# Gated cross-attention, then six windowed-attention layers with GELU-gated feed-forward

A Trainium2 kernel in raw Bass, and a series of changes to it. Each change is traced through the code, then its result is given.

The kernel first applies a gated cross-attention to four batches and keeps the tokens, channel-major, in `stream`. It then works through 24 turns, one per layer and batch, each of 16 slots (u, s); each of the four compute engines walks the same slots and takes pipeline steps at fixed lags behind the projection, so that scores come at lag 8, output matmuls at lag 10 and `keep_o` copies into `attn_T` at lag 11. The feed-forward part of a turn follows one and two turns later and passes all its matmul results through one PSUM bank, `PS_FF`. Many buffers are two deep, and counting semaphores order all work between engines as well as dependent steps on the vector engine. The tensor, vector, scalar and GPSIMD engines compute, while the sync queue loads the weights of the next layer.

## The inputs

The reference program's inputs, by name, type and shape:

~~~text
x: float32 [4, 512, 128]
ctx_2048: float32 [4, 32, 256]
mask_BxS2_ik0: int32 [4, 32]
g_xattn: float32 [1]
g_ffn: float32 [1]
L0_xattn_b: float32 [1]
L0_ffn_Wqkv: float32 [6, 128, 3072]
L0_ffn_q_scale: float32 [6, 64]
L0_ffn_k_scale: float32 [6, 64]
L0_ffn_Wo: float32 [6, 1024, 128]
L0_ffn_ln_g: float32 [6, 128]
L0_ffn_ln_b: float32 [6, 128]
L0_ffn_W1: float32 [6, 128, 682]
L0_ffn_b1: float32 [6, 682]
L0_ffn_W2: float32 [6, 341, 128]
L0_ffn_b2: float32 [6, 128]
~~~

## The kernel

This version passes the check below. Parts that the changes do not touch are left out, as marked.

~~~python
from contextlib import ExitStack
import numpy as np
import concourse.bass as bass
from concourse import mybir
F32 = mybir.dt.float32
BF16 = mybir.dt.bfloat16
I32 = mybir.dt.int32
ALU = mybir.AluOpType
ACT = mybir.ActivationFunctionType
AX = mybir.AxisListType.X
P = 128
BATCHES, TOKENS, DIM = 4, 512, 128
DEPTH, HEADS, DHEAD, WINDOW = 6, 16, 64, 32
HALF = DHEAD // 2
INNER = HEADS * DHEAD
HIDDEN = int(DIM * 4 * 2 / 3)
QK_SCALE = 8.0
NORM_FLOOR = 1e-12
LN_EPS = 1e-5
BLOCKS = TOKENS // P
SLOTS = 4
PAIRS = HEADS // 2
QT = 64
KT = QT + WINDOW
TURNS = DEPTH * BATCHES
PER_TURN = BLOCKS * SLOTS
HID_PARTS = (114, 114, 113)
HID_MAX = 114
MASKED = -float(2 ** 100)
XHEADS, XKEYS = 8, 32
XDEPTH = DIM // XHEADS
XSCALE = float(XDEPTH) ** -0.5
C_IDENT = 0
C_BAND = C_IDENT + P
C_HEADK = C_BAND + 2 * KT
C_HEADV = C_HEADK + XHEADS
C_COS_Q = C_HEADV + 2 * P
C_SIN_Q = C_COS_Q + BLOCKS * DHEAD
C_COS_K = C_SIN_Q + BLOCKS * DHEAD
C_SIN_K = C_COS_K + BLOCKS * DHEAD
C_END = C_SIN_K + BLOCKS * DHEAD
def shape_constants():
# ... lines 43 to 61 left out
    for at_cos, at_sin, s in ((C_COS_Q, C_SIN_Q, scale), (C_COS_K, C_SIN_K, 1.0 / scale)):
        cos = np.tile(np.cos(freqs) * s, 2)
        sin = np.tile(np.sin(freqs) * s, 2) * sign
# ... lines 65 to 67 left out
def build(nc, x, ctx_mem, mask, g_xattn, g_ffn, xb, wqkv, q_scale, k_scale, wo, ln_g, ln_b, w1, b1, w2, b2,
          consts, out):
    ctx = ExitStack()
    with ctx:
        def sb(name, shape, dt=F32):
            return ctx.enter_context(nc.sbuf_tensor(name, shape, dt))
        def sem(name):
            return ctx.enter_context(nc.semaphore(name))
# ... lines 76 to 119 left out
        ps = ctx.enter_context(nc.psum_tensor("ps", [P, 8, 512], F32))
        PS_V, PS_QKT, PS_S, PS_PT, PS_O, PS_FF = 2, 3, 4, 5, 6, 7
# ... lines 122 to 142 left out
        ff_norm_ready, gate_kept, gelu_ready, hidden_ready, stream_ready = (
            sem(n) for n in ("ff_norm_ready", "gate_kept", "gelu_ready", "hidden_ready", "stream_ready"))
        def after(eng, s, value):
            if not isinstance(value, int) or value > 0:
                eng.wait_ge(s, value)
        def turns(eng, slot):
            def turn(it, nominal):
                for u in range(BLOCKS):
                    for s in range(SLOTS):
                        slot(it, nominal, u, s)
            turn(0, 0)
            turn(1, 1)
            with eng.Fori(2, TURNS - 1) as it:
                turn(it, 2)
            for last in range(TURNS - 1, TURNS + 3):
                turn(last, last)
        def in_body(nominal, u, s, lag):
            return 0 <= PER_TURN * nominal + SLOTS * u + s - lag < PER_TURN * TURNS
        def ff_turn(it, nominal, lag):
            return it - lag if 0 <= nominal - lag < TURNS else None
        def pick(tensor, index):
            if isinstance(index, int):
                return tensor[:, index, :]
            return tensor[:, bass.ds(index, 1), :].rearrange("p a n -> p (a n)")
        spare = attn_T[:, :, :].rearrange("p j t -> p (j t)")
        places = iter(np.cumsum([0, 512, 512, 128, 128, 1024, 1024]).tolist())
        def part(at, count, n):
            return spare[:, at:at + count * n].rearrange("p (a n) -> p a n", n=n)
        ctx_k = part(next(places), BATCHES, DIM)[0:XKEYS]
# ... lines 172 to 186 left out
        def keep_q(copy, side, cs, cu):
            src = ps[side * QT:(side + 1) * QT, PS_QKT, :].rearrange("p (j t q) -> p j t q", j=4, t=2)
            dst = q_diag[side * QT:(side + 1) * QT, cu % 2, :, 4 * cs:4 * cs + 4, side * QT:(side + 1) * QT]
            return copy(dst.rearrange("p t j q -> p j t q"), src)
        def keep_o(eng, copy, side, u, s):
            g = (SLOTS * u + s - 11) % PER_TURN
            tile, half = g // 2, g % 2
            src = ps[side * QT:(side + 1) * QT, PS_O, :].rearrange("p (j x q) -> p j x q", j=4, x=2)[:, :, side, :]
            return copy(attn_T[side * QT:(side + 1) * QT, 4 * half:4 * half + 4, QT * tile:QT * (tile + 1)], src)
        block = ctx.enter_context(nc.Block())
        FF_LOADS = 16 * (1 + 3 * len(HID_PARTS) + 3)
        @block.sync
        def _(sp):
# ... lines 200 to 207 left out
            for dst, src in ((xbias[:, :], xb), (gates[:, 0:1], g_xattn), (gates[:, 1:2], g_ffn)):
                sp.dma_start(dst, src.rearrange("(o n) -> o n", o=1).to_broadcast([P, 1])).then_inc(small_in, 16)
            for n, src in ((0, q_scale), (2, k_scale)):
                s3 = src.rearrange("(o l) d -> o l d", o=1)
                sp.dma_start(head_scales[:, n, :, :], s3.to_broadcast([P, DEPTH, DHEAD])).then_inc(scales_in, 16)
                for h in range(2):
                    sp.dma_start(head_scales[:, n + 1, :, h * HALF:(h + 1) * HALF],
                                 s3[:, :, (1 - h) * HALF:(2 - h) * HALF].to_broadcast([P, DEPTH, HALF])
                                 ).then_inc(scales_in, 16)
            def load_wqkv(place, row):
                sp.dma_start(pick(wqkv_sb, place), rows(wqkv, row, DIM)).then_inc(wqkv_in, 16)
            def rows(t, at, n):
                return t[at:at + n, :] if isinstance(at, int) else t[bass.ds(at, n), :]
            def load_wo(layer):
                sp.dma_start(wo_sb[:, :, :], rows(wo, layer * INNER, INNER).rearrange("(j p) c -> p j c", p=P)
                             ).then_inc(wo_in, 16)
            def load_ff(layer):
                sp.dma_start(w1_sb[:, :], rows(w1, layer * DIM, DIM)).then_inc(ff_w_in, 16)
                at = 0
                for j, m in enumerate(HID_PARTS):
                    sp.dma_start(w2_sb[0:m, j, :], rows(w2, layer * HIDDEN + at, m)).then_inc(ff_w_in, 16)
                    for part in range(2):
                        sp.dma_start(b1_sb[0:m, part, j:j + 1], rows(b1, layer * 2 * HIDDEN + part * HIDDEN + at, m)
                                     ).then_inc(ff_w_in, 16)
                    at += m
                for dst, src in ((ln_g_sb, ln_g), (ln_b_sb, ln_b), (b2_sb, b2)):
                    sp.dma_start(dst[:, :], rows(src, layer * DIM, DIM)).then_inc(ff_w_in, 16)
# ... lines 235 to 239 left out
            def next_layer(layer, wqkv_too):
                sp.wait_ge(wo_ready, BATCHES * layer)
                load_wo(layer)
                sp.wait_ge(w2_ready, BATCHES * layer)
                sp.wait_ge(stream_ready, BATCHES * layer)
                load_ff(layer)
                if wqkv_too:
                    sp.wait_ge(proj_ready, PER_TURN * BATCHES * layer)
                    sp.wait_ge(v_ready, PER_TURN * BATCHES * layer)
                    sp.wait_ge(wqkv_in, 16 * (layer + 1))
                    load_wqkv((layer + 1) % 2, (layer + 1) * DIM)
# ... lines 251 to 258 left out
        H_DVE, H_ACT, H_PE = 29, 3, 5
        @block.gpsimd
        def _(pool):
# ... lines 262 to 269 left out
            def tables(turn):
                for n, at in enumerate((C_COS_Q, C_SIN_Q, C_COS_K, C_SIN_K)):
                    base = const[:, at:at + BLOCKS * DHEAD].rearrange("p (o u d) -> p o u d", o=1, d=DHEAD)
                    if isinstance(turn, int):
                        dst = rot[:, turn % 2:turn % 2 + 1, n, :, :]
                        scales = head_scales[:, n, turn // BATCHES:turn // BATCHES + 1, :]
                    else:
                        dst = rot[:, bass.ds(turn % 2, 1), n, :, :]
                        scales = head_scales[:, n, bass.ds(turn // BATCHES, 1), :]
                    scales = scales.rearrange("p o (u d) -> p o u d", u=1).to_broadcast([P, 1, BLOCKS, DHEAD])
                    last = pool.tensor_tensor(dst, base, scales, ALU.mult)
                last.then_inc(tables_ready, 1)
# ... lines 282 to 285 left out
            def slot(it, nominal, u, s):
                K = PER_TURN * it + SLOTS * u + s
                if in_body(nominal, u, s, 1):
                    c = K - 1
                    cs, cu, ct = (s - 1) % SLOTS, (u if s else (u - 1) % BLOCKS), (it if s or u else it - 1)
                    pool.wait_ge(scales_in, 16 * 6)
                    pool.wait_ge(normed_ready, c + 1)
                    after(pool, rotated_ready, c - 1)
                    pool.wait_ge(tables_ready, ct + 1)
                    src = normed[:, cs % 2, :].rearrange("p (h x d) -> p h x d", x=2, d=HALF)
                    dst = sin_part[:, cs % 2, :].rearrange("p (h x d) -> p h x d", x=2, d=HALF)
                    n = 1 if cs < 2 else 3
                    table = rot[:, ct % 2:ct % 2 + 1, n, cu, :] if isinstance(ct, int) else \
                        rot[:, bass.ds(ct % 2, 1), n, cu, :]
                    for h in range(2):
                        part = table[:, :, h * HALF:(h + 1) * HALF].to_broadcast([P, 8, HALF])
                        last = pool.tensor_tensor(dst[:, :, h, :], src[:, :, 1 - h, :], part, ALU.mult)
                    last.then_inc(sin_ready, 1)
                    pool.wait_ge(sin_ready, c + 1)
                    pool.wait_ge(cos_ready, c + 1)
                    r = 4 * (cu % 2) + cs
                    pool.tensor_tensor(rotated[:, r, :], rotated[:, r, :], sin_part[:, cs % 2, :],
                                       ALU.add).then_inc(rotated_ready, 1)
                if in_body(nominal, u, s, 0):
                    pool.wait_ge(floored_ready, K + 1)
                    pool.tensor_tensor(inv_norm[:, s, :], norm2_floored[:, s, :], minus_half[:, :],
                                       ALU.pow).then_inc(inv_norm_ready, 1)
                if s == 3 and u == 1 and nominal + 1 < TURNS:
                    pool.wait_ge(scales_in, 16 * 6)
                    pool.wait_ge(cos_ready, PER_TURN * it)
                    tables(it + 1)
            turns(pool, slot)
        @block.scalar
        def _(act):
# ... lines 320 to 327 left out
                act.activation(h_exp, h_logit, ACT.Exp).then_inc(head_act, 1)
                act.wait_ge(head_dve, d + 26)
                act.activation(h_stat[:, 4, :], h_stat[:, 3, :], ACT.Sqrt, bias=ln_eps[:, :]).then_inc(head_act, 1)
            def slot(it, nominal, u, s):
                K = PER_TURN * it + SLOTS * u + s
                if in_body(nominal, u, s, 11):
                    G = K - 11
                    act.wait_ge(o_ready, G + 1)
                    if (s, u) == (3, 2):
                        after(act, wo_ready, it)
                    keep_o(act, act.copy, 0, u, s).then_inc(o_top_kept, 1)
                if in_body(nominal, u, s, 5):
                    c = K - 5
                    cs, cu = (s - 5) % SLOTS, (SLOTS * u + s - 5) // SLOTS % BLOCKS
                    act.wait_ge(qkT_ready, c + 1)
                    after(act, s_ready, c - cs - 4)
                    if cs == 0 and nominal <= 1:
                        act.wait_ge(setup_pool, 2)
                    if cs < 2:
                        keep_q(act.copy, 0, cs, cu).then_inc(q_top_ready, 1)
                    else:
                        j = cs - 2
                        act.copy(k_T[:, 4 * j:4 * j + 4, WINDOW + P * cu:WINDOW + P * (cu + 1)],
                                 ps[:, PS_QKT, :].rearrange("p (j t) -> p j t", j=4)).then_inc(k_ready, 1)
                if in_body(nominal, u, s, 1):
                    c = K - 1
                    cs, cu = (s - 1) % SLOTS, (SLOTS * u + s - 1) // SLOTS % BLOCKS
                    act.wait_ge(v_ready, c + 1)
                    after(act, o_ready, c - 15)
                    act.copy(v_tile[:, 2 * cu + cs // 2, 512 * (cs % 2):512 * (cs % 2) + 512],
                             ps[0:KT, PS_V, :]).then_inc(v_kept, 1)
                if in_body(nominal, u, s, 8):
                    G = K - 8
                    act.wait_ge(neg_max_ready, G + 1)
                    after(act, pT_ready, G - 1)
                    for j in range(4):
                        last = act.activation(probs[:, s % 2, j, :], ps[:, PS_S, j * KT:(j + 1) * KT], ACT.Exp,
                                              bias=neg_max[:, s % 2, j:j + 1], scale=QK_SCALE,
                                              accum_out=row_sum[:, s % 2, j:j + 1])
                    last.then_inc(exp_ready, 1)
                if in_body(nominal, u, s, 0):
                    act.wait_ge(proj_ready, K + 1)
                    after(act, norm2_ready, K - 1)
                    act.activation(squares[:, s % 2, :], ps[:, s % 2, :], ACT.Square).then_inc(squares_ready, 1)
                if in_body(nominal, u, s, 9):
                    G = K - 9
                    act.wait_ge(pT_ready, G + 1)
                    after(act, o_ready, G - 1)
                    act.copy(probs_T[:, (s - 1) % 2, :, :],
                             ps[0:KT, PS_PT, :].rearrange("p (j q) -> p j q", j=4)).then_inc(pT_kept, 1)
                t = ff_turn(it, nominal, 1)
                if t is not None and (u, s) == (3, 1):
                    act.wait_ge(centred, t + 1)
                    act.activation(ff_std[:, :], ff_in[:, :], ACT.Square).then_inc(ff_sq_ready, 1)
                if t is not None and (u, s) == (3, 2):
                    act.wait_ge(var_ready, t + 1)
                    after(act, ff_norm_ready, t)
                    act.activation(ff_std[:, :], ps[:, PS_FF, :], ACT.Sqrt, bias=ln_eps[:, :]).then_inc(std_ready, 1)
                t = ff_turn(it, nominal, 2)
                if t is not None and (u, s) == (0, 3):
                    act.wait_ge(gate_kept, 3 * t + 3)
                    act.activation(gate_sb[:, :, :], gate_sb[:, :, :], ACT.Gelu).then_inc(gelu_ready, 1)
            turns(act, slot)
        @block.vector
        def _(dve):
# ... lines 393 to 399 left out
            dve.wait_ge(setup_dve, 2)
            dve.tensor_scalar(bias, bias, -1.0, 1e30, ALU.add, ALU.mult).then_inc(setup_dve, 1)
            dve.wait_ge(head_pe, 1)
            head_of_row = const[:, C_HEADK:C_HEADK + XHEADS].rearrange("p (h k) -> p h k", k=1)
# ... lines 404 to 418 left out
            with dve.Fori(0, BATCHES) as b:
                base, n = H_DVE * b, [0]
                tiles = x_tok[:, bass.ds(b * BLOCKS, BLOCKS), :]
                def step(ins):
                    n[0] += 1
                    ins.then_inc(head_dve, 1)
                    dve.wait_ge(head_dve, base + n[0])
                def stat(i):
                    return h_stat[:, i, :]
                def wide(ap, shape):
                    return ap.rearrange("p (a c) -> p a c", c=1).to_broadcast(shape)
                def layernorm(act_count):
                    step(dve.tensor_reduce(stat(0), h_x, AX, ALU.add))
                    step(dve.tensor_scalar(stat(1), stat(0), 1.0 / DIM, None, ALU.mult))
                    step(dve.tensor_tensor(h_x, h_x, wide(stat(1), [P, BLOCKS, DIM]), ALU.subtract))
                    step(dve.tensor_tensor(h_sq, h_x, h_x, ALU.mult))
                    step(dve.tensor_reduce(stat(2), h_sq, AX, ALU.add))
                    step(dve.tensor_scalar(stat(3), stat(2), 1.0 / DIM, None, ALU.mult))
                    dve.wait_ge(head_act, H_ACT * b + act_count)
                    step(dve.reciprocal(stat(5), stat(4)))
                    step(dve.tensor_tensor(h_x, h_x, wide(stat(5), [P, BLOCKS, DIM]), ALU.mult))
# ... lines 440 to 448 left out
                step(dve.scalar_tensor_tensor(lg, logits, XSCALE, logit_bias[:, bass.ds(b, 1), :].to_broadcast(rows32),
                                              ALU.mult, ALU.add))
                step(dve.tensor_reduce(h_red, lg, AX, ALU.max))
                step(dve.tensor_tensor(lg, lg, wide(h_red, rows32), ALU.subtract))
                dve.wait_ge(head_act, H_ACT * b + 2)
                step(dve.tensor_reduce(h_red, ex, AX, ALU.add))
                step(dve.reciprocal(h_inv, h_red))
                step(dve.tensor_tensor(ex, ex, wide(h_inv, rows32), ALU.mult))
                dve.wait_ge(head_pe, H_PE * b + 4)
                step(dve.tensor_copy(h_expT, ps[:, 4:6, :].rearrange("p a n -> p (a n)")))
                dve.wait_ge(head_pe, H_PE * b + 5)
                step(dve.tensor_scalar(h_x, ps[:, 6, :].rearrange("p (a c) -> p a c", c=P), tanh_gates[:, 0:1], None,
                                       ALU.mult))
                step(dve.tensor_tensor(h_x, h_x, tiles, ALU.add))
                step(dve.tensor_scalar(tiles, h_x, 1.0, None, ALU.mult))
                layernorm(3)
                dve.wait_ge(head_pe, H_PE * b + 6)
                step(dve.tensor_copy(pick(stream, b), ps[:, 7, :]))
            def shift(it, u):
                src = pick(stream, it % BATCHES)
                lo, at = P * u, WINDOW + P * u
                dve.tensor_copy(shifted[0:QT, at:at + P], src[0:QT, lo:lo + P])
                first = 1 if u == 0 else 0
                dve.tensor_copy(shifted[QT:P, at + first:at + P], src[QT:P, lo - 1 + first:lo + P - 1]
                                ).then_inc(shifted_ready, 1)
            shift(0, 0)
            shift(0, 1)
            def slot(it, nominal, u, s):
                K = PER_TURN * it + SLOTS * u + s
                if in_body(nominal, u, s, 11):
                    G = K - 11
                    dve.wait_ge(o_ready, G + 1)
                    if (s, u) == (3, 2):
                        after(dve, wo_ready, it)
                    keep_o(dve, dve.tensor_copy, 1, u, s).then_inc(o_low_kept, 1)
                if in_body(nominal, u, s, 5) and (s - 5) % SLOTS < 2:
                    c = K - 5
                    cs, cu = (s - 5) % SLOTS, (SLOTS * u + s - 5) // SLOTS % BLOCKS
                    dve.wait_ge(qkT_ready, c + 1)
                    after(dve, s_ready, c - cs - 4)
                    if cs == 0 and nominal <= 1:
                        dve.wait_ge(setup_pool, 2)
                    keep_q(dve.tensor_copy, 1, cs, cu).then_inc(q_low_ready, 1)
                if s == 0 and nominal * BLOCKS + u + 2 < TURNS * BLOCKS:
                    after(dve, proj_ready, K)
                    after(dve, v_ready, K)
                    shift(it if u < 2 else it + 1, (u + 2) % BLOCKS)
                if in_body(nominal, u, s, 8):
                    G = K - 8
                    dve.wait_ge(s_ready, G + 1)
                    scores = ps[:, PS_S, 0:4 * KT].rearrange("p (j k) -> p j k", j=4)
                    dve.tensor_reduce(row_max[:, s % 2, :], scores, AX, ALU.max).then_inc(max_ready, 1)
                    dve.wait_ge(max_ready, G + 1)
                    dve.tensor_scalar(neg_max[:, s % 2, :], row_max[:, s % 2, :], -QK_SCALE, None,
                                      ALU.mult).then_inc(neg_max_ready, 1)
                if in_body(nominal, u, s, 1):
                    c = K - 1
                    cs, cu, ct = (s - 1) % SLOTS, (u if s else (u - 1) % BLOCKS), (it if s or u else it - 1)
                    dve.wait_ge(inv_norm_ready, c + 1)
                    after(dve, sin_ready, c - 1)
                    heads = normed[:, cs % 2, :].rearrange("p (h d) -> p h d", h=8)
                    dve.tensor_tensor(heads, ps[:, cs % 2, :].rearrange("p (h d) -> p h d", h=8),
                                      inv_norm[:, cs, :].rearrange("p (h d) -> p h d", d=1)
                                      .to_broadcast([P, 8, DHEAD]), ALU.mult).then_inc(normed_ready, 1)
                    dve.wait_ge(normed_ready, c + 1)
                    dve.wait_ge(tables_ready, ct + 1)
                    after(dve, qkT_ready, c - 7)
                    n = 0 if cs < 2 else 2
                    table = rot[:, ct % 2:ct % 2 + 1, n, cu, :] if isinstance(ct, int) else \
                        rot[:, bass.ds(ct % 2, 1), n, cu, :]
                    dve.tensor_tensor(rotated[:, 4 * (cu % 2) + cs, :].rearrange("p (h d) -> p h d", h=8), heads,
                                      table.to_broadcast([P, 8, DHEAD]), ALU.mult).then_inc(cos_ready, 1)
                if in_body(nominal, u, s, 8):
                    G, r = K - 8, s % 2
                    dve.wait_ge(exp_ready, G + 1)
                    dve.reciprocal(inv_sum[:, r, :], row_sum[:, r, :]).then_inc(inv_sum_ready, 1)
                    dve.wait_ge(inv_sum_ready, G + 1)
                    dve.tensor_tensor(probs[:, r, :, :], probs[:, r, :, :],
                                      inv_sum[:, r, :].rearrange("p (j k) -> p j k", k=1).to_broadcast([P, 4, KT]),
                                      ALU.mult).then_inc(probs_ready, 1)
                if in_body(nominal, u, s, 0):
                    dve.wait_ge(squares_ready, K + 1)
                    dve.tensor_reduce(norm2[:, s, :], squares[:, s % 2, :].rearrange("p (h d) -> p h d", h=8), AX,
                                      ALU.add).then_inc(norm2_ready, 1)
                    dve.wait_ge(norm2_ready, K + 1)
                    dve.tensor_scalar(norm2_floored[:, s, :], norm2[:, s, :], NORM_FLOOR ** 2, None,
                                      ALU.max).then_inc(floored_ready, 1)
                feed_forward(it, nominal, u, s)
            def feed_forward(it, nominal, u, s):
                t = ff_turn(it, nominal, 1)
                if t is not None and (u, s) == (2, 3):
                    dve.wait_ge(wo_ready, t + 1)
                    dve.tensor_tensor(mid[:, :], ps[:, PS_FF, :], pick(stream, t % BATCHES), ALU.add
                                      ).then_inc(mid_ready, 1)
                    dve.wait_ge(mid_ready, t + 1)
                    dve.tensor_copy(ff_in[0:QT, :], mid[0:QT, :])
                    dve.memset(ff_in[QT:P, 0:1], 0.0)
                    dve.tensor_copy(ff_in[QT:P, 1:TOKENS], mid[QT:P, 0:TOKENS - 1]).then_inc(ff_in_ready, 1)
                if t is not None and (u, s) == (3, 1):
                    dve.wait_ge(mean_ready, t + 1)
                    dve.tensor_tensor(ff_in[:, :], ff_in[:, :], ps[:, PS_FF, :], ALU.subtract).then_inc(centred, 1)
                if t is not None and (u, s) == (3, 3):
                    dve.wait_ge(std_ready, t + 1)
                    dve.reciprocal(ff_std[:, :], ff_std[:, :]).then_inc(ff_dve, 1)
                    dve.wait_ge(ff_dve, 2 * t + 1)
                    dve.wait_ge(ff_w_in, FF_LOADS * (t // BATCHES + 1))
                    dve.scalar_tensor_tensor(ff_norm[:, :], ff_in[:, :], ln_g_sb[:, 0:1], ff_std[:, :],
                                             ALU.mult, ALU.mult).then_inc(ff_dve, 1)
                    dve.wait_ge(ff_dve, 2 * t + 2)
                    dve.tensor_scalar(ff_norm[:, :], ff_norm[:, :], ln_b_sb[:, 0:1], None, ALU.add
                                      ).then_inc(ff_norm_ready, 1)
                t = ff_turn(it, nominal, 2)
                if t is None:
                    return
                if (u, s) in ((0, 1), (0, 2), (0, 3)):
                    j = s - 1
                    m = HID_PARTS[j]
                    dve.wait_ge(gate_ready, 3 * t + j + 1)
                    after(dve, w2_ready, t)
                    dve.tensor_scalar(gate_sb[0:m, j, :], ps[0:m, PS_FF, :], b1_sb[0:m, 1, j:j + 1], None, ALU.add
                                      ).then_inc(gate_kept, 1)
                if (u, s) in ((1, 0), (1, 1), (1, 2)):
                    m = HID_PARTS[s]
                    dve.wait_ge(lin_ready, 3 * t + s + 1)
                    dve.wait_ge(gelu_ready, t + 1)
                    dve.scalar_tensor_tensor(gate_sb[0:m, s, :], ps[0:m, PS_FF, :], b1_sb[0:m, 0, s:s + 1],
                                             gate_sb[0:m, s, :], ALU.add, ALU.mult).then_inc(hidden_ready, 1)
                if (u, s) == (2, 0):
                    dve.wait_ge(w2_ready, t + 1)
                    dve.scalar_tensor_tensor(pick(stream, t % BATCHES), ps[:, PS_FF, :], b2_sb[:, 0:1], mid[:, :],
                                             ALU.add, ALU.add).then_inc(stream_ready, 1)
            turns(dve, slot)
            for b in range(BATCHES):
                tiles = x_tok[:, b * BLOCKS:(b + 1) * BLOCKS, :]
                dve.wait_ge(tail_pe, b + 1)
                dve.scalar_tensor_tensor(tiles, ps[:, b, :].rearrange("p (t c) -> p t c", c=DIM),
                                         tanh_gates[:, 1:2], tiles, ALU.mult, ALU.add).then_inc(tail_dve, 1)
        @block.tensor
        def _(pe):
            pe.wait_ge(const_in, 16)
            pe.wait_ge(ctx_in, 16 * 5)
            for b in range(BATCHES):
                last = nc.tensor.transpose(ps[:, 0, b * XKEYS:(b + 1) * XKEYS], ctx_k[:, b, :], ident[0:XKEYS, 0:XKEYS])
            last.then_inc(head_pe, 1)
            pe.wait_ge(setup_dve, 4)
            with pe.Fori(0, BATCHES) as b:
                def transposed(bank, src):
                    for i in range(BLOCKS):
                        last = nc.tensor.transpose(ps[:, bank, i * P:(i + 1) * P], src[:, i, :], ident)
                    return last
                d = H_DVE * b
# ... lines 600 to 602 left out
                for i in range(BLOCKS):
                    last = nc.tensor.matmul(ps[:, 2 + i // 2, 256 * (i % 2):256 * (i % 2) + 256], h_T[:, i, :],
                                            pick(key_diag, b), start=True, stop=True)
                last.then_inc(head_pe, 1)
                pe.wait_ge(head_dve, d + 16)
                for i in range(2 * BLOCKS):
                    last = nc.tensor.transpose(ps[:, 4 + i // 4, P * (i % 4):P * (i % 4) + P],
                                               h_exp[:, P * i:P * (i + 1)], ident)
                last.then_inc(head_pe, 1)
                pe.wait_ge(head_dve, d + 17)
                for i in range(BLOCKS):
                    for j in range(2):
                        last = nc.tensor.matmul(ps[:, 6, P * i:P * (i + 1)], h_expT[:, P * (2 * i + j):P * (2 * i + j + 1)],
                                                pick(value_diag, 2 * b + j), start=(j == 0), stop=(j == 1))
                last.then_inc(head_pe, 1)
                pe.wait_ge(head_dve, d + 28)
                transposed(7, h_x).then_inc(head_pe, 1)
            pe.wait_ge(head_dve, H_DVE * BATCHES)
            pe.wait_ge(setup_pool, 1)
            def slot(it, nominal, u, s):
                K = PER_TURN * it + SLOTS * u + s
                half = s % 2
                if in_body(nominal, u, s, 8):
                    G = K - 8
                    gu = (u - 2) % BLOCKS
                    pe.wait_ge(q_top_ready, 2 * (BLOCKS * it + u - 2) + half + 1)
                    pe.wait_ge(q_low_ready, 2 * (BLOCKS * it + u - 2) + half + 1)
                    pe.wait_ge(k_ready, 2 * (BLOCKS * it + u - 2) + half + 1)
                    after(pe, exp_ready, G)
                    first = 0 if gu == 0 and s < 2 else 1
                    nc.tensor.matmul(ps[:, PS_S, 0:4 * KT].rearrange("p (j k) -> p j k", j=4), ident_bf[:, :],
                                     band_bf[:, first:first + 1, :].to_broadcast([P, 4, KT]), start=True, stop=False,
                                     skip_group_check=True)
                    t0 = P * gu + QT * (s // 2)
                    for j in range(4):
                        pair = 4 * half + j
                        last = nc.tensor.matmul(ps[:, PS_S, j * KT:(j + 1) * KT], q_diag[:, gu % 2, s // 2, pair, :],
                                                k_T[:, pair, t0:t0 + KT], start=False, stop=(j == 3),
                                                skip_group_check=True)
                    last.then_inc(s_ready, 1)
                if in_body(nominal, u, s, 0):
                    pe.wait_ge(wqkv_in, 16 * (it // BATCHES + 1))
                    pe.wait_ge(shifted_ready, BLOCKS * it + u + 1)
                    after(pe, normed_ready, K - 1)
                    nc.tensor.matmul(ps[:, s % 2, :], shifted[:, WINDOW + P * u:WINDOW + P * (u + 1)],
                                     weights(it, 512 * s), start=True, stop=True).then_inc(proj_ready, 1)
                if in_body(nominal, u, s, 9):
                    G = K - 9
                    pe.wait_ge(probs_ready, G + 1)
                    after(pe, pT_kept, G)
                    for j in range(4):
                        last = nc.tensor.transpose(ps[0:KT, PS_PT, P * j:P * (j + 1)], probs[:, (s - 1) % 2, j, :], ident)
                    last.then_inc(pT_ready, 1)
                if in_body(nominal, u, s, 0):
                    after(pe, v_kept, K)
                    t0 = P * u + QT * (s // 2)
                    nc.tensor.matmul(ps[0:KT, PS_V, :], shifted[:, t0:t0 + KT], weights(it, 2 * INNER + 512 * half),
                                     start=True, stop=True).then_inc(v_ready, 1)
                if in_body(nominal, u, s, 4):
                    c = K - 4
                    pe.wait_ge(rotated_ready, c + 1)
                    blocks_before = BLOCKS * it + u - 1
                    if s < 3:
                        after(pe, q_top_ready, 2 * blocks_before + min(s, 2))
                        after(pe, q_low_ready, 2 * blocks_before + min(s, 2))
                    after(pe, k_ready, 2 * blocks_before + max(s - 2, 0))
                    for j in range(4):
                        last = nc.tensor.transpose(ps[:, PS_QKT, P * j:P * (j + 1)],
                                                   rotated[:, 4 * ((u - 1) % 2) + s, P * j:P * (j + 1)], ident)
                    last.then_inc(qkT_ready, 1)
                if in_body(nominal, u, s, 10):
                    G = K - 10
                    g = (SLOTS * u + s - 10) % PER_TURN
                    pe.wait_ge(pT_kept, G + 1)
                    after(pe, o_top_kept, G)
                    after(pe, o_low_kept, G)
                    pe.wait_ge(v_kept, G + 1)
                    for j in range(4):
                        pair = 4 * (g % 2) + j
                        last = nc.tensor.matmul(ps[:, PS_O, P * j:P * (j + 1)], v_tile[:, g // 2, P * pair:P * (pair + 1)],
                                                probs_T[:, s % 2, j, :], start=True, stop=True)
                    last.then_inc(o_ready, 1)
                feed_forward(it, nominal, u, s)
            def weights(it, at):
                if isinstance(it, int):
                    return wqkv_sb[:, it // BATCHES % 2, at:at + 512]
                return wqkv_sb[:, bass.ds(it // BATCHES % 2, 1), at:at + 512].rearrange("p a n -> p (a n)")
            def feed_forward(it, nominal, u, s):
                bank = ps[:, PS_FF, :]
                t = ff_turn(it, nominal, 1)
                if t is not None and (u, s) == (2, 2):
                    pe.wait_ge(o_top_kept, PER_TURN * (t + 1))
                    pe.wait_ge(o_low_kept, PER_TURN * (t + 1))
                    pe.wait_ge(wo_in, 16 * (t // BATCHES + 1))
                    after(pe, stream_ready, t)
                    for j in range(PAIRS):
                        last = nc.tensor.matmul(bank, wo_sb[:, j, :], attn_T[:, j, :], start=(j == 0),
                                                stop=(j == PAIRS - 1))
                    last.then_inc(wo_ready, 1)
                if t is not None and (u, s) == (3, 0):
                    pe.wait_ge(ff_in_ready, t + 1)
                    nc.tensor.matmul(bank, mean_w[:, :], ff_in[:, :], start=True, stop=True).then_inc(mean_ready, 1)
                if t is not None and (u, s) == (3, 2):
                    pe.wait_ge(ff_sq_ready, t + 1)
                    nc.tensor.matmul(bank, mean_w[:, :], ff_std[:, :], start=True, stop=True).then_inc(var_ready, 1)
                t = ff_turn(it, nominal, 2)
                if t is None:
                    return
                at = (0, HID_PARTS[0], HID_PARTS[0] + HID_PARTS[1])
                if (u, s) in ((0, 0), (0, 1), (0, 2)):
                    pe.wait_ge(ff_norm_ready, t + 1)
                    pe.wait_ge(ff_w_in, FF_LOADS * (t // BATCHES + 1))
                    after(pe, gate_kept, 3 * t + s)
                    nc.tensor.matmul(bank[0:HID_PARTS[s]], w1_sb[:, HIDDEN + at[s]:HIDDEN + at[s] + HID_PARTS[s]],
                                     ff_norm[:, :], start=True, stop=True).then_inc(gate_ready, 1)
                if (u, s) in ((0, 3), (1, 0), (1, 1)):
                    j = (s + 1) % 4
                    pe.wait_ge(gate_kept, 3 * t + 3)
                    after(pe, hidden_ready, 3 * t + j)
                    nc.tensor.matmul(bank[0:HID_PARTS[j]], w1_sb[:, at[j]:at[j] + HID_PARTS[j]],
                                     ff_norm[:, :], start=True, stop=True).then_inc(lin_ready, 1)
                if (u, s) == (1, 3):
                    pe.wait_ge(hidden_ready, 3 * t + 3)
                    for j, m in enumerate(HID_PARTS):
                        last = nc.tensor.matmul(bank, w2_sb[0:m, j, :], gate_sb[0:m, j, :], start=(j == 0), stop=(j == 2))
                    last.then_inc(w2_ready, 1)
            turns(pe, slot)
            pe.wait_ge(stream_ready, TURNS)
            for b in range(BATCHES):
                for i in range(BLOCKS):
                    last = nc.tensor.transpose(ps[:, b, i * P:(i + 1) * P], stream[:, b, i * P:(i + 1) * P], ident)
                last.then_inc(tail_pe, 1)
_INS = ['x', 'ctx_2048', 'mask_BxS2_ik0', 'g_xattn', 'g_ffn', 'L0_xattn_b', 'L0_ffn_Wqkv', 'L0_ffn_q_scale',
        'L0_ffn_k_scale', 'L0_ffn_Wo', 'L0_ffn_ln_g', 'L0_ffn_ln_b', 'L0_ffn_W1', 'L0_ffn_b1', 'L0_ffn_W2',
        'L0_ffn_b2']
_SHAPES = {'L0_ffn_Wqkv': (DEPTH * DIM, 3 * INNER), 'L0_ffn_Wo': (DEPTH * INNER, DIM),
# ... lines 739 to 741 left out
def kernel(**inputs):
# ... lines 743 to 748 left out
    for name in _INS:
# ... lines 750 to 752 left out
        args.append(nc.dram_tensor(f"in_{name}_dram", a.shape, _mybir.dt.from_np(a.dtype), kind="ExternalInput").ap())
    arrays["consts_dram"] = shape_constants()
    args.append(nc.dram_tensor("consts_dram", (P, C_END), F32, kind="ExternalInput").ap())
    args.append(nc.dram_tensor("out_dram", (BATCHES, TOKENS, DIM), F32, kind="ExternalOutput").ap())
# ... lines 757 to 760 left out
~~~

## The check

Each version is built for the chip and then run in the instruction-level simulator with its race detector on. The run must end, and the outputs must be finite and agree with the reference within bounds. A version can fail by a data race (a PSUM bank conflict among them), a semaphore race, a deadlock, NaN or inf, wrong values, a read of memory that it has not written, or a refusal by the build. The simulator fills memory that was never written with NaN and refuses most reads of bytes that still belong to an earlier tile.

## Change 1, to the kernel above

~~~diff
--- before.py
+++ after.py
@@ -501,6 +501,7 @@
                     dve.wait_ge(max_ready, G + 1)
                     dve.tensor_scalar(neg_max[:, s % 2, :], row_max[:, s % 2, :], -QK_SCALE, None,
                                       ALU.mult).then_inc(neg_max_ready, 1)
+                feed_forward(it, nominal, u, s)
                 if in_body(nominal, u, s, 1):
                     c = K - 1
                     cs, cu, ct = (s - 1) % SLOTS, (u if s else (u - 1) % BLOCKS), (it if s or u else it - 1)
@@ -533,7 +534,6 @@
                     dve.wait_ge(norm2_ready, K + 1)
                     dve.tensor_scalar(norm2_floored[:, s, :], norm2[:, s, :], NORM_FLOOR ** 2, None,
                                       ALU.max).then_inc(floored_ready, 1)
-                feed_forward(it, nominal, u, s)
             def feed_forward(it, nominal, u, s):
                 t = ff_turn(it, nominal, 1)
                 if t is not None and (u, s) == (2, 3):
@@ -544,7 +544,7 @@
                     dve.tensor_copy(ff_in[0:QT, :], mid[0:QT, :])
                     dve.memset(ff_in[QT:P, 0:1], 0.0)
                     dve.tensor_copy(ff_in[QT:P, 1:TOKENS], mid[QT:P, 0:TOKENS - 1]).then_inc(ff_in_ready, 1)
-                if t is not None and (u, s) == (3, 1):
+                if t is not None and (u, s) == (3, 0):
                     dve.wait_ge(mean_ready, t + 1)
                     dve.tensor_tensor(ff_in[:, :], ff_in[:, :], ps[:, PS_FF, :], ALU.subtract).then_inc(centred, 1)
                 if t is not None and (u, s) == (3, 3):
@@ -560,8 +560,8 @@
                 t = ff_turn(it, nominal, 2)
                 if t is None:
                     return
-                if (u, s) in ((0, 1), (0, 2), (0, 3)):
-                    j = s - 1
+                if (u, s) in ((0, 0), (0, 1), (0, 2)):
+                    j = s
                     m = HID_PARTS[j]
                     dve.wait_ge(gate_ready, 3 * t + j + 1)
                     after(dve, w2_ready, t)
@@ -573,7 +573,7 @@
                     dve.wait_ge(gelu_ready, t + 1)
                     dve.scalar_tensor_tensor(gate_sb[0:m, s, :], ps[0:m, PS_FF, :], b1_sb[0:m, 0, s:s + 1],
                                              gate_sb[0:m, s, :], ALU.add, ALU.mult).then_inc(hidden_ready, 1)
-                if (u, s) == (2, 0):
+                if (u, s) == (1, 3):
                     dve.wait_ge(w2_ready, t + 1)
                     dve.scalar_tensor_tensor(pick(stream, t % BATCHES), ps[:, PS_FF, :], b2_sb[:, 0:1], mid[:, :],
                                              ALU.add, ALU.add).then_inc(stream_ready, 1)
@@ -622,6 +622,7 @@
             def slot(it, nominal, u, s):
                 K = PER_TURN * it + SLOTS * u + s
                 half = s % 2
+                feed_forward(it, nominal, u, s)
                 if in_body(nominal, u, s, 8):
                     G = K - 8
                     gu = (u - 2) % BLOCKS
@@ -682,7 +683,6 @@
                         last = nc.tensor.matmul(ps[:, PS_O, P * j:P * (j + 1)], v_tile[:, g // 2, P * pair:P * (pair + 1)],
                                                 probs_T[:, s % 2, j, :], start=True, stop=True)
                     last.then_inc(o_ready, 1)
-                feed_forward(it, nominal, u, s)
             def weights(it, at):
                 if isinstance(it, int):
                     return wqkv_sb[:, it // BATCHES % 2, at:at + 512]
@@ -690,15 +690,18 @@
             def feed_forward(it, nominal, u, s):
                 bank = ps[:, PS_FF, :]
                 t = ff_turn(it, nominal, 1)
-                if t is not None and (u, s) == (2, 2):
-                    pe.wait_ge(o_top_kept, PER_TURN * (t + 1))
-                    pe.wait_ge(o_low_kept, PER_TURN * (t + 1))
-                    pe.wait_ge(wo_in, 16 * (t // BATCHES + 1))
-                    after(pe, stream_ready, t)
-                    for j in range(PAIRS):
+                if t is not None and (u, s) in ((2, 2), (2, 3)):
+                    part = s - 2
+                    if part == 0:
+                        pe.wait_ge(wo_in, 16 * (t // BATCHES + 1))
+                        after(pe, stream_ready, t)
+                    pe.wait_ge(o_top_kept, PER_TURN * t + 15 + part)
+                    pe.wait_ge(o_low_kept, PER_TURN * t + 15 + part)
+                    for j in range(4 * part, 4 * part + 4):
                         last = nc.tensor.matmul(bank, wo_sb[:, j, :], attn_T[:, j, :], start=(j == 0),
                                                 stop=(j == PAIRS - 1))
-                    last.then_inc(wo_ready, 1)
+                    if part == 1:
+                        last.then_inc(wo_ready, 1)
                 if t is not None and (u, s) == (3, 0):
                     pe.wait_ge(ff_in_ready, t + 1)
                     nc.tensor.matmul(bank, mean_w[:, :], ff_in[:, :], start=True, stop=True).then_inc(mean_ready, 1)
@@ -715,11 +718,10 @@
                     after(pe, gate_kept, 3 * t + s)
                     nc.tensor.matmul(bank[0:HID_PARTS[s]], w1_sb[:, HIDDEN + at[s]:HIDDEN + at[s] + HID_PARTS[s]],
                                      ff_norm[:, :], start=True, stop=True).then_inc(gate_ready, 1)
-                if (u, s) in ((0, 3), (1, 0), (1, 1)):
-                    j = (s + 1) % 4
+                if (u, s) in ((1, 0), (1, 1), (1, 2)):
                     pe.wait_ge(gate_kept, 3 * t + 3)
-                    after(pe, hidden_ready, 3 * t + j)
-                    nc.tensor.matmul(bank[0:HID_PARTS[j]], w1_sb[:, at[j]:at[j] + HID_PARTS[j]],
+                    after(pe, hidden_ready, 3 * t + s)
+                    nc.tensor.matmul(bank[0:HID_PARTS[s]], w1_sb[:, at[s]:at[s] + HID_PARTS[s]],
                                      ff_norm[:, :], start=True, stop=True).then_inc(lin_ready, 1)
                 if (u, s) == (1, 3):
                     pe.wait_ge(hidden_ready, 3 * t + 3)
~~~

The change moves the tensor engine's `feed_forward` to the slot start and the vector engine's after `neg_max`, takes several steps a slot earlier or later, and splits the `wo_sb` product across two slots. Two things are to be checked: whether each half's `o_top_kept` and `o_low_kept` counts cover every `attn_T` column it reads, and whether every moved wait on `PS_FF` can be met without deadlock.

`keep_o` stores group g in rows j = `4 * half` to `4 * half + 3` of `attn_T`, with `half = g % 2`. Part 0 reads j = 0 to 3, last written by g = 14, and waits for 16t + 15 on both counters. Part 1 reads j = 4 to 7, last written by g = 15, and waits for 16t + 16. All columns are covered. Matmuls issued between the parts go to other banks, and the Trainium skill (PSUM — Partial Sum Buffer) says a starting matmul clears bits only in its own bank, so the sum carries over.

Groups 14 and 15 are copied at the head of slots (2, 1) and (2, 2), from outputs issued one slot earlier. The copies in (2, 3) wait for `wo_ready`, which part 1 posts before anything else in that tensor slot.

Every other tensor step waits for an earlier slot: mean (3, 0) for `ff_in_ready` of (2, 3), variance (3, 2) for (3, 1), gate and linear steps for the slots before them, `w2_ready`'s matmuls for (1, 2). The vector steps need matmuls from the start of their own slot or earlier. No circle forms.

Verdict: it passes the check.

Result: the version passed the check.

## Change 2, to the kernel above

~~~diff
--- before.py
+++ after.py
@@ -501,6 +501,14 @@
                     dve.wait_ge(max_ready, G + 1)
                     dve.tensor_scalar(neg_max[:, s % 2, :], row_max[:, s % 2, :], -QK_SCALE, None,
                                       ALU.mult).then_inc(neg_max_ready, 1)
+                if in_body(nominal, u, s, 9):
+                    G, r = K - 9, (s - 1) % 2
+                    dve.wait_ge(exp_ready, G + 1)
+                    dve.reciprocal(inv_sum[:, r, :], row_sum[:, r, :]).then_inc(inv_sum_ready, 1)
+                    dve.wait_ge(inv_sum_ready, G + 1)
+                    dve.tensor_tensor(probs[:, r, :, :], probs[:, r, :, :],
+                                      inv_sum[:, r, :].rearrange("p (j k) -> p j k", k=1).to_broadcast([P, 4, KT]),
+                                      ALU.mult).then_inc(probs_ready, 1)
                 if in_body(nominal, u, s, 1):
                     c = K - 1
                     cs, cu, ct = (s - 1) % SLOTS, (u if s else (u - 1) % BLOCKS), (it if s or u else it - 1)
@@ -518,14 +526,6 @@
                         rot[:, bass.ds(ct % 2, 1), n, cu, :]
                     dve.tensor_tensor(rotated[:, 4 * (cu % 2) + cs, :].rearrange("p (h d) -> p h d", h=8), heads,
                                       table.to_broadcast([P, 8, DHEAD]), ALU.mult).then_inc(cos_ready, 1)
-                if in_body(nominal, u, s, 8):
-                    G, r = K - 8, s % 2
-                    dve.wait_ge(exp_ready, G + 1)
-                    dve.reciprocal(inv_sum[:, r, :], row_sum[:, r, :]).then_inc(inv_sum_ready, 1)
-                    dve.wait_ge(inv_sum_ready, G + 1)
-                    dve.tensor_tensor(probs[:, r, :, :], probs[:, r, :, :],
-                                      inv_sum[:, r, :].rearrange("p (j k) -> p j k", k=1).to_broadcast([P, 4, KT]),
-                                      ALU.mult).then_inc(probs_ready, 1)
                 if in_body(nominal, u, s, 0):
                     dve.wait_ge(squares_ready, K + 1)
                     dve.tensor_reduce(norm2[:, s, :], squares[:, s % 2, :].rearrange("p (h d) -> p h d", h=8), AX,
~~~

The change moves the softmax normalisation of `probs` on the vector engine from lag 8 to lag 9, placing it after the next group's `neg_max`. Two things are to be checked: whether `probs`, `row_sum` and `inv_sum` of a group stay intact in their two-deep buffers until the later normalisation, and whether the tensor engine's `probs_ready` wait in that same slot can be met without a cycle.

Group G uses index G % 2 of `probs`, `row_sum` and `inv_sum`; in slot K = G + 9, `(s - 1) % 2` is that same index. The next user is group G + 2, whose `ACT.Exp` waits for `pT_ready` G + 1. The transposes that post this waited for `probs_ready` G + 1, posted by the multiply, which itself waited for `inv_sum_ready` G + 1. The next reciprocal into that index waits for `exp_ready` G + 3, behind the same chain. All three buffers stay intact.

In slot K the tensor engine issues the scores of group K - 8, then the projection, and only then waits for `probs_ready` K - 8. Ahead of that multiply, the vector engine's slot K needs `o_ready` K - 10, `qkT_ready` K - 4, at (2, 3) `wo_ready` and, at s = 0, `proj_ready` and `v_ready` K, all from tensor slot K - 1.

It also needs `s_ready` K - 7, issued ahead of the transposes, and `exp_ready` K - 8 from scalar slot K - 1, whose own `pT_ready` wait reaches back to tensor slot K - 2. The vector engine's earlier `feed_forward` steps need tensor slot K - 1 or older. None needs the waiting transposes.

Verdict: it passes the check.

Result: the version passed the check.

## Change 3, to the kernel above

~~~diff
--- before.py
+++ after.py
@@ -501,6 +501,7 @@
                     dve.wait_ge(max_ready, G + 1)
                     dve.tensor_scalar(neg_max[:, s % 2, :], row_max[:, s % 2, :], -QK_SCALE, None,
                                       ALU.mult).then_inc(neg_max_ready, 1)
+                feed_forward(it, nominal, u, s)
                 if in_body(nominal, u, s, 1):
                     c = K - 1
                     cs, cu, ct = (s - 1) % SLOTS, (u if s else (u - 1) % BLOCKS), (it if s or u else it - 1)
@@ -533,7 +534,6 @@
                     dve.wait_ge(norm2_ready, K + 1)
                     dve.tensor_scalar(norm2_floored[:, s, :], norm2[:, s, :], NORM_FLOOR ** 2, None,
                                       ALU.max).then_inc(floored_ready, 1)
-                feed_forward(it, nominal, u, s)
             def feed_forward(it, nominal, u, s):
                 t = ff_turn(it, nominal, 1)
                 if t is not None and (u, s) == (2, 3):
@@ -544,7 +544,7 @@
                     dve.tensor_copy(ff_in[0:QT, :], mid[0:QT, :])
                     dve.memset(ff_in[QT:P, 0:1], 0.0)
                     dve.tensor_copy(ff_in[QT:P, 1:TOKENS], mid[QT:P, 0:TOKENS - 1]).then_inc(ff_in_ready, 1)
-                if t is not None and (u, s) == (3, 1):
+                if t is not None and (u, s) == (3, 0):
                     dve.wait_ge(mean_ready, t + 1)
                     dve.tensor_tensor(ff_in[:, :], ff_in[:, :], ps[:, PS_FF, :], ALU.subtract).then_inc(centred, 1)
                 if t is not None and (u, s) == (3, 3):
@@ -560,8 +560,8 @@
                 t = ff_turn(it, nominal, 2)
                 if t is None:
                     return
-                if (u, s) in ((0, 1), (0, 2), (0, 3)):
-                    j = s - 1
+                if (u, s) in ((0, 0), (0, 1), (0, 2)):
+                    j = s
                     m = HID_PARTS[j]
                     dve.wait_ge(gate_ready, 3 * t + j + 1)
                     after(dve, w2_ready, t)
@@ -573,7 +573,7 @@
                     dve.wait_ge(gelu_ready, t + 1)
                     dve.scalar_tensor_tensor(gate_sb[0:m, s, :], ps[0:m, PS_FF, :], b1_sb[0:m, 0, s:s + 1],
                                              gate_sb[0:m, s, :], ALU.add, ALU.mult).then_inc(hidden_ready, 1)
-                if (u, s) == (2, 0):
+                if (u, s) == (1, 3):
                     dve.wait_ge(w2_ready, t + 1)
                     dve.scalar_tensor_tensor(pick(stream, t % BATCHES), ps[:, PS_FF, :], b2_sb[:, 0:1], mid[:, :],
                                              ALU.add, ALU.add).then_inc(stream_ready, 1)
@@ -622,6 +622,7 @@
             def slot(it, nominal, u, s):
                 K = PER_TURN * it + SLOTS * u + s
                 half = s % 2
+                feed_forward(it, nominal, u, s)
                 if in_body(nominal, u, s, 8):
                     G = K - 8
                     gu = (u - 2) % BLOCKS
@@ -682,7 +683,6 @@
                         last = nc.tensor.matmul(ps[:, PS_O, P * j:P * (j + 1)], v_tile[:, g // 2, P * pair:P * (pair + 1)],
                                                 probs_T[:, s % 2, j, :], start=True, stop=True)
                     last.then_inc(o_ready, 1)
-                feed_forward(it, nominal, u, s)
             def weights(it, at):
                 if isinstance(it, int):
                     return wqkv_sb[:, it // BATCHES % 2, at:at + 512]
@@ -715,11 +715,10 @@
                     after(pe, gate_kept, 3 * t + s)
                     nc.tensor.matmul(bank[0:HID_PARTS[s]], w1_sb[:, HIDDEN + at[s]:HIDDEN + at[s] + HID_PARTS[s]],
                                      ff_norm[:, :], start=True, stop=True).then_inc(gate_ready, 1)
-                if (u, s) in ((0, 3), (1, 0), (1, 1)):
-                    j = (s + 1) % 4
+                if (u, s) in ((1, 0), (1, 1), (1, 2)):
                     pe.wait_ge(gate_kept, 3 * t + 3)
-                    after(pe, hidden_ready, 3 * t + j)
-                    nc.tensor.matmul(bank[0:HID_PARTS[j]], w1_sb[:, at[j]:at[j] + HID_PARTS[j]],
+                    after(pe, hidden_ready, 3 * t + s)
+                    nc.tensor.matmul(bank[0:HID_PARTS[s]], w1_sb[:, at[s]:at[s] + HID_PARTS[s]],
                                      ff_norm[:, :], start=True, stop=True).then_inc(lin_ready, 1)
                 if (u, s) == (1, 3):
                     pe.wait_ge(hidden_ready, 3 * t + 3)
~~~

The change moves the tensor engine's `feed_forward` to the slot start and the vector engine's after `neg_max`, and renumbers several steps' slots, leaving the `wo_sb` product whole in slot (2, 2). Two things are to be checked: whether the `o_top_kept` and `o_low_kept` waits, now at that slot's start, can be met without deadlock, and whether each `PS_FF` result is read before the next matmul overwrites it.

The product of turn t waits at the start of slot (2, 2) for 16(t + 1) copies on each counter. The last, group 16t + 15, is the `keep_o` that opens slot (2, 2) on the scalar and vector engines. It needs `o_ready` 16t + 16, posted by the output matmuls of tensor slot (2, 1). The slots (2, 1) of both copying engines need tensor work up to (2, 1) only. The wait is met, and `wo_ready` is posted before the copies of (2, 3) ask for it.

On `PS_FF`, the product waits for `stream_ready` t, posted by the read in (1, 3). The mean matmul waits for `ff_in_ready`, after `mid` has read the product. The variance waits for `ff_sq_ready`, whose square waited for `centred`. The first gate waits for `ff_norm_ready`, behind `std_ready`.

Later gates wait for `gate_kept` 3t + s, the linear matmuls for `gate_kept` 3t + 3 and `hidden_ready` 3t + s, and the last product for `hidden_ready` 3t + 3. Each count is posted by the reader of the previous result, in an earlier slot. Every result is read before it is overwritten.

Verdict: it passes the check.

Result: the version passed the check.

## Change 4, on top of change 1

~~~diff
--- before.py
+++ after.py
@@ -534,6 +534,7 @@
                     dve.wait_ge(norm2_ready, K + 1)
                     dve.tensor_scalar(norm2_floored[:, s, :], norm2[:, s, :], NORM_FLOOR ** 2, None,
                                       ALU.max).then_inc(floored_ready, 1)
+                feed_forward(it, nominal, u, s)
             def feed_forward(it, nominal, u, s):
                 t = ff_turn(it, nominal, 1)
                 if t is not None and (u, s) == (2, 3):
~~~

The change adds a second call of the vector engine's `feed_forward` at the end of `slot`, keeping the one after `neg_max`. Two things are to be checked: whether the in-place updates of `ff_in`, `ff_std` and `gate_sb` take effect exactly once per turn, and whether `gate_kept`, `hidden_ready`, `ff_dve` and `stream_ready` still advance by the counts that their waits assume.

The two calls take the same arguments, so each block is issued twice in its slot. The mean would be subtracted twice from `ff_in` in (3, 0), `ff_std` inverted twice in (3, 3), and `gate_sb` updated twice in turn 2. Per turn, `gate_kept` and `hidden_ready` would gain 6 instead of 3, `ff_dve` 4 instead of 2, `stream_ready` 2 instead of 1. Both places are broken, yet an earlier block decides: slot (2, 3) of turn 1, t = 0.

Its first call reads `PS_FF` into `mid` and makes `ff_in_ready` 1. The tensor engine finishes slot (2, 3), opens (3, 0) with `pe.wait_ge(ff_in_ready, t + 1)`, finds it met, and writes the mean into bank 7.

The second call, at the end of vector slot (2, 3), waits only for `wo_ready` 1 and reads bank 7 for `mid` again. The vector engine's newest tie to the tensor engine is `squares_ready`, behind the projection of slot (2, 3), which precedes the mean matmul. Read and write are unordered, and the Trainium skill (PSUM — Partial Sum Buffer) calls such overlap a hardware collision error.

Verdict: it fails with a data race.

Result: the version failed with a data race.

~~~text
PsumBankConflict: PSUM bank conflict (core 0): DVE READ(ps) and the earlier PE WRITE(ps) both use PSUM bank 7, partitions 0-31, and nothing orders them: the earlier instruction is PE instruction #525 and engine DVE is only synchronized with PE instructions through #511. Two engines may not access one 2048-byte PSUM bank within the same 32-partition quadrant at the same time, reads included and whether or not their bytes overlap (here partitions 0-127 on PE and 0-127 on DVE): the bank is one single-ported RAM per partition and the hardware does not arbitrate. On trn2 the NEFF runs to completion and NRT reports TRAINIUM_NC_ERROR_TYPE_PSUM_COLLISION (NRT_EXEC_COMPLETED_WITH_ERR, code 1004), a colliding read can return corrupted data and a colliding Activation or DVE write is mostly dropped; measured for every pairing of a PE write, an Activation read or write and a DVE read or write in one block, clean across quadrants and across banks. Order the two with a semaphore wait, or put them on different banks. (neuron-cc's scheduler fences such pairs, in a pass concourse does not run; Tile serializes the accesses to each PSUM bank.)
[cut]
~~~

## Change 5, on top of change 2

~~~diff
--- before.py
+++ after.py
@@ -334,7 +334,7 @@
                     G = K - 11
                     act.wait_ge(o_ready, G + 1)
                     if (s, u) == (3, 2):
-                        after(act, wo_ready, it)
+                        after(act, wo_ready, it - 1)
                     keep_o(act, act.copy, 0, u, s).then_inc(o_top_kept, 1)
                 if in_body(nominal, u, s, 5):
                     c = K - 5
@@ -479,7 +479,7 @@
                     G = K - 11
                     dve.wait_ge(o_ready, G + 1)
                     if (s, u) == (3, 2):
-                        after(dve, wo_ready, it)
+                        after(dve, wo_ready, it - 1)
                     keep_o(dve, dve.tensor_copy, 1, u, s).then_inc(o_low_kept, 1)
                 if in_body(nominal, u, s, 5) and (s - 5) % SLOTS < 2:
                     c = K - 5
@@ -690,7 +690,7 @@
             def feed_forward(it, nominal, u, s):
                 bank = ps[:, PS_FF, :]
                 t = ff_turn(it, nominal, 1)
-                if t is not None and (u, s) == (2, 2):
+                if t is not None and (u, s) == (2, 3):
                     pe.wait_ge(o_top_kept, PER_TURN * (t + 1))
                     pe.wait_ge(o_low_kept, PER_TURN * (t + 1))
                     pe.wait_ge(wo_in, 16 * (t // BATCHES + 1))
~~~

The change moves the tensor engine's `wo_sb` product from slot (2, 2) to (2, 3) and lowers the `wo_ready` wait before `keep_o` by one turn on both copying engines. Two things are to be checked: whether the product reads all of `attn_T` before `keep_o` writes the next turn's first columns, and whether `wo_ready` still arrives in time for the `mid` step in slot (2, 3).

In turn 1, `after(act, wo_ready, it - 1)` has value 0 and waits for nothing, and so on the vector engine. Tensor slot (2, 3) has K = 27: its output matmuls, for group 17, make `o_ready` 18. Only after them does `feed_forward` issue the eight products of t = 0. In slot (3, 0) `keep_o` for group 17 waits for `o_ready` 18 alone, since the `wo_ready` test applies only at `(s, u) == (3, 2)`. It writes `attn_T` j = 4 to 7, columns 0 to 63, which the products for those j still have to read. On the scalar engine nothing orders them.

A second fault precedes in time: the output matmuls of group 17 wait for 17 copies, so group 16 has already replaced columns of j = 0 to 3. Those accesses are ordered, so they give wrong values and no race; values are compared only at the end.

For `mid`, the vector engine waits for `wo_ready` 1 at the end of slot (2, 3). Tensor slot (2, 3) needs from that vector slot only `keep_o` and the normalisation of `probs`, both issued earlier, so `wo_ready` arrives. The race on `attn_T` remains.

Verdict: it fails with a data race.

Result: the version failed with a data race.

~~~text
RaceCondition: Single-core race (core 0)
WRITE(attn_T) without proper synchronization with prior op READ(attn_T) which is PE instruction #521, but this WRITE is only synchronized with PE instructions through #516.
Prior Instruction I-5496 :  PE Matmult out=[dt.float32@ps_set+3584:[[4096, 128], [1, 512]]] in=[dt.float32@attn_T_set+2048:[[4096, 128], [1, 512]], dt.float32@wo_sb_set+512:[[1024, 128], [1, 128]]] start_tensor_calc=False stop_tensor_calc=False tile_size=(128, 128) tile_position=(0, 0) 
Current Instruction I-1622 : ACT TensorCopy wait:S[o_ready]>=18 out=[dt.float32@attn_T_set+2048:[[4096, 64], [512, 4], [1, 64]]] in=[dt.float32@ps_set+3072:[[4096, 64], [128, 4], [1, 64]]]  update:S[o_top_kept]++1
~~~

## Change 6, on top of change 1

~~~diff
--- before.py
+++ after.py
@@ -544,7 +544,7 @@
                     dve.tensor_copy(ff_in[0:QT, :], mid[0:QT, :])
                     dve.memset(ff_in[QT:P, 0:1], 0.0)
                     dve.tensor_copy(ff_in[QT:P, 1:TOKENS], mid[QT:P, 0:TOKENS - 1]).then_inc(ff_in_ready, 1)
-                if t is not None and (u, s) == (3, 0):
+                if t is not None and (u, s) == (3, 1):
                     dve.wait_ge(mean_ready, t + 1)
                     dve.tensor_tensor(ff_in[:, :], ff_in[:, :], ps[:, PS_FF, :], ALU.subtract).then_inc(centred, 1)
                 if t is not None and (u, s) == (3, 3):
~~~

The change moves the vector engine's subtraction of the mean from `ff_in` from slot (3, 0) to slot (3, 1). Two things are to be checked: whether `centred` can arrive for the scalar engine's square in slot (3, 1), and so for the variance matmul at the start of slot (3, 2), without a cycle, and whether the mean in `PS_FF` stays untouched until the later subtraction reads it.

The subtraction now sits after `neg_max` in vector slot (3, 1). Before it that slot needs `o_ready` and `qkT_ready` from tensor slot (3, 0), and `s_ready` from the score matmuls of tensor slot (3, 1), which wait for the exponential of scalar slot (3, 0). `mean_ready` comes from the start of tensor slot (3, 0). The scalar engine's square is the last step of its slot (3, 1). The exponential and `squares` that the vector engine needs later in that slot are issued before the square. So `centred` arrives, `ff_sq_ready` follows, and the variance matmul at the start of (3, 2) can start; tensor slot (3, 1) has no feed-forward step and needs neither semaphore. No circle forms.

The mean is written to `PS_FF` in tensor slot (3, 0). The next matmul into that bank is the variance, in (3, 2), behind `pe.wait_ge(ff_sq_ready, t + 1)`. That count follows the square, which waits for `centred` t + 1, and `centred` is posted when the subtraction completes. The scalar engine reads the bank only after `var_ready`. The mean is therefore untouched until it has been read.

Verdict: it passes the check.

Result: the version passed the check.

## Change 7, on top of change 2

~~~diff
--- before.py
+++ after.py
@@ -334,7 +334,7 @@
                     G = K - 11
                     act.wait_ge(o_ready, G + 1)
                     if (s, u) == (3, 2):
-                        after(act, wo_ready, it)
+                        after(act, wo_ready, it - 1)
                     keep_o(act, act.copy, 0, u, s).then_inc(o_top_kept, 1)
                 if in_body(nominal, u, s, 5):
                     c = K - 5
@@ -479,7 +479,7 @@
                     G = K - 11
                     dve.wait_ge(o_ready, G + 1)
                     if (s, u) == (3, 2):
-                        after(dve, wo_ready, it)
+                        after(dve, wo_ready, it - 1)
                     keep_o(dve, dve.tensor_copy, 1, u, s).then_inc(o_low_kept, 1)
                 if in_body(nominal, u, s, 5) and (s - 5) % SLOTS < 2:
                     c = K - 5
~~~

The change lowers the `wo_ready` wait before the first `keep_o` of a turn from `it` to `it - 1` on the scalar and vector engines. Two things are to be checked: whether the remaining waits, `o_ready` among them, order the previous turn's `wo_sb` product before `keep_o` overwrites `attn_T`, and whether that product still sees only its own turn's columns once `o_top_kept` and `o_low_kept` reach its counts.

In turn 1, `it - 1` is 0, so `after(act, wo_ready, it - 1)` and its twin on the vector engine wait for nothing. Tensor slot (2, 2) has K = 26: it issues the output matmuls of group K - 10 = 16, which make `o_ready` 17, and only then, in `feed_forward` at the slot end, the eight products of t = 0 that read `attn_T`. The `keep_o` of group 16 opens slot (2, 3) and waits for `o_ready` 17. That count is posted ahead of the first product. The earlier waits of both copying engines reach only matmuls issued before those outputs.

The copy writes `attn_T` j = 0 to 3, columns 0 to 63, and the first product reads j = 0 over all 512 columns. So the vector engine's write and the tensor engine's read are unordered, a data race on `attn_T`; the scalar engine's half stands the same way.

For the second place, the product waits for 16 on `o_top_kept` and `o_low_kept`. These are lower bounds and do not hold back copy 17, so the product may also see columns of the next turn.

Verdict: it fails with a data race.

Result: the version failed with a data race.

~~~text
RaceCondition: Single-core race (core 0)
WRITE(attn_T) without proper synchronization with prior op READ(attn_T) which is PE instruction #498, but this WRITE is only synchronized with PE instructions through #497.
Prior Instruction I-5457 :  PE Matmult wait:S[wo_in]>=16 out=[dt.float32@ps_set+3584:[[4096, 128], [1, 512]]] in=[dt.float32@attn_T_set:[[4096, 128], [1, 512]], dt.float32@wo_sb_set:[[1024, 128], [1, 128]]] start_tensor_calc=True stop_tensor_calc=False tile_size=(128, 128) tile_position=(0, 0) 
Current Instruction I-3295 : DVE TensorCopy wait:S[o_ready]>=17 out=[dt.float32@attn_T_set+262144:[[4096, 64], [512, 4], [1, 64]]] in=[dt.float32@ps_set+265280:[[4096, 64], [128, 4], [1, 64]]]  update:S[o_low_kept]++1
~~~
